# A change to a kernel

A Trainium2 kernel in raw Bass. Each change is traced through the code before it is run; then its result is given, and at the end why.

## The inputs

From the reference program:

~~~python
kernel_name = 'mk_conv_seq_d2_conv_nhwc128_r2_6e53fd'
~~~

The reference program's inputs, by name, type and shape:

~~~text
x: float32 [1, 256, 256, 64]
L0_conv_mask: float32 [1, 256, 256]
L0_conv_ln_w: float32 [64]
L0_conv_ln_b: float32 [64]
L0_conv_W_ap: float32 [64, 64]
L0_conv_b_ap: float32 [64]
L0_conv_W_ag: float32 [64, 64]
L0_conv_b_ag: float32 [64]
L0_conv_W_bp: float32 [64, 64]
L0_conv_b_bp: float32 [64]
L0_conv_W_bg: float32 [64, 64]
L0_conv_b_bg: float32 [64]
L0_conv_W_z: float32 [64, 64]
L0_conv_b_z: float32 [64]
L1_conv_ln1_w: float32 [64]
L1_conv_ln1_b: float32 [64]
L1_conv_left1: float32 [64, 64]
L1_conv_left2: float32 [64, 64]
L1_conv_right1: float32 [64, 64]
L1_conv_right2: float32 [64, 64]
L1_conv_ln2_w: float32 [64]
L1_conv_ln2_b: float32 [64]
L1_conv_out_w: float32 [64, 64]
L1_conv_gate: float32 [64, 64]
~~~

## The kernel

This version passes the check below. Parts that the changes do not touch are left out, as marked.

~~~python
from contextlib import ExitStack
import concourse.bass as bass
from concourse import mybir
F32 = mybir.dt.float32
BF16 = mybir.dt.bfloat16
ALU = mybir.AluOpType
ACT = mybir.ActivationFunctionType
P = 128
C = 64
N = 256
HALVES = N // P
EPS = 1e-5
COLS = 8
STEPS = P // COLS
GRP = 16
GROUPS = P // GRP
CHUNKS = HALVES * GROUPS
UNROLL = 4
LAG = 4
CG = 8
START = 4
def after(step):
    return START + 1 + step
SEGMENTS = [
    dict(norm=("z", 0, 0), gen=None, contract=False),
    dict(norm=("z", 1, 0), gen=None, contract=False),
    dict(norm=("z", 0, 1), gen=(0, "rhs", "col", 0), contract=False),
    dict(norm=("z", 1, 1), gen=(0, "lhs", "row", 0), contract=True),
    dict(norm=("x", 0, 0), gen=(0, "lhs", "row", 1), contract=True),
    dict(norm=("x", 1, 0), gen=(0, "rhs", "col", 1), contract=True),
    dict(norm=("x", 1, 1), gen=(0, "lhs", "row", 0), contract=True),
    dict(norm=("x", 0, 1), gen=(1, "lhs", "row", 1), contract=False),
    dict(norm=None, gen=(1, "rhs", "row", 1), contract=True),
    dict(norm=("p", 1, 1), gen=(1, "rhs", "row", 0), contract=True),
    dict(norm=("p", 1, 0), gen=(1, "lhs", "row", 0), contract=True),
    dict(norm=("p", 0, 0), gen=(1, "rhs", "row", 1), contract=True),
    dict(norm=("p", 0, 1), gen=None, contract=False),
]
X_BASE = 4 * STEPS
P_BASE = 8 * STEPS
GROUPS_C = C // CG
def number_segments():
    m = k = e = rows = cols = 0
    for seg in SEGMENTS:
        seg.update(m0=m, k0=k, e0=e, rows0=rows, cols0=cols)
        m += STEPS if seg["norm"] else 0
        k += CHUNKS if seg["gen"] else 0
        rows += CHUNKS if seg["gen"] and seg["gen"][2] == "row" else 0
        cols += CHUNKS if seg["gen"] and seg["gen"][2] == "col" else 0
        e += GROUPS_C if seg["contract"] else 0
number_segments()
ROUNDS = STEPS // UNROLL
def walk(eng, seg, body, before_tail=None):
    def looking_back(r, j):
        def at(lag):
            back = j < lag
            r1, j1 = (r - 1, j - lag + UNROLL) if back else (r, j - lag)
            if isinstance(r, int) and not 0 <= r1 < ROUNDS:
                return None
            return r1, j1
        return at
    for j in range(UNROLL):
        body(looking_back(0, j))
    with eng.Fori(1, ROUNDS, 1) as r:
        for j in range(UNROLL):
            body(looking_back(r, j))
    if before_tail:
        before_tail()
    if seg["norm"]:
        for j in range(LAG):
            body(looking_back(ROUNDS, j), tail=True)
def number(r, j):
    return UNROLL * r + j
def triangle_layers(nc, x, mask, ln_w, ln_b, W_ap, b_ap, W_ag, b_ag, W_bp, b_bp, W_bg, b_bg,
                    W_z, b_z, ln1_w, ln1_b, left1, left2, right1, right2, ln2_w, ln2_b, out_w,
                    gate, out):
    x3, out3 = x[0], out[0]
    xt_dram = [nc.dram_tensor(f"xt{n}", [HALVES, P, GROUPS, N, GRP], BF16).ap() for n in range(2)]
    x1_dram = nc.dram_tensor("x1", [N, N, C], F32).ap()
    with ExitStack() as ctx:
        def sb(name, shape, dt=F32):
            return ctx.enter_context(nc.sbuf_tensor(name, shape, dt))
        def sem(name):
            return ctx.enter_context(nc.semaphore(name))
        operand = {"lhs": sb("lhs", [P, HALVES, C, P]), "rhs": sb("rhs", [P, HALVES, C, P])}
        quad = sb("quad", [P, P, C])
        chunk = sb("chunk", [P, 2, P * GRP], BF16)
        sig = sb("sig", [P, 2, COLS, C])
        masks = sb("masks", [P, 2, HALVES, N])
        mask_kj, mask_ki = masks[:, 0], masks[:, 1]
        xin = sb("xin", [P, 4, COLS, C])
# ... lines 92 to 94 left out
        xt = sb("xt", [P, 2, GROUPS, GRP, GRP], BF16)
# ... lines 96 to 113 left out
        banks = [ctx.enter_context(nc.psum_tensor(f"bank{n}", [P, 2, 512], F32)) for n in range(2)]
        ps_t = ctx.enter_context(nc.psum_tensor("ps_t", [P, COLS // 2, P], F32))
        ps_w = ctx.enter_context(nc.psum_tensor("ps_w", [P, COLS, C], F32))
        ps_x = ctx.enter_context(nc.psum_tensor("ps_x", [P, 2, COLS, P], BF16))
# ... lines 118 to 124 left out
        x_stored = [sem(f"x_stored{n}") for n in range(4)]
        chunk_landed = [sem(f"chunk_landed{n}") for n in range(2)]
        cols_landed, gchunk_landed = sem("cols_landed"), sem("gchunk_landed")
        cols_spread, gate_spread = sem("cols_spread"), sem("gate_spread")
        xt_stored = [sem(f"xt_stored{n}") for n in range(2)]
# ... lines 130 to 132 left out
        x_turned, xt_done = sem("x_turned"), sem("xt_done")
        projected, gated, masked, made = sem("projected"), sem("gated"), sem("masked"), sem("made")
        contracted, quad_done = sem("contracted"), sem("quad_done")
        paired, turned, turned_out = sem("paired"), sem("turned"), sem("turned_out")
        mixed, added = sem("mixed"), sem("added")
        gate_mm, gate_sig, scaled, summed = (sem("gate_mm"), sem("gate_sig"), sem("scaled"),
                                             sem("summed"))
        scratch = quad[:, :, :].rearrange("p j c -> p (j c)")
        at = [0]
        def temp(rows, width):
            at[0] += width
            return scratch[0:rows, at[0] - width:at[0]]
# ... lines 145 to 161 left out
        def column(v):
            return v.rearrange("(c a) -> c a", a=1)
        def row(v):
            return v.rearrange("(a c) -> a c", a=1)
        loads = []
        for n, (dst, wg, wv, bg, bv, layer) in enumerate(sets):
# ... lines 168 to 180 left out
        LOADED = 16 * (len(loads) + len(loads_diag))
        block = ctx.enter_context(nc.Block())
        @block.sync
        def _(sp):
            for s in x_stored:
                sp.sem_inc(s, 16)
            for dst, src in loads:
                sp.dma_start(dst, src).then_inc(loaded, 16)
            sp.wait_ge(zeroed, 1)
            for dst, src in loads_diag:
                sp.dma_start(dst, src).then_inc(loaded, 16)
            def load_x(seg, r, j):
                kind, rh, ch = seg["norm"]
                m = seg["m0"] + number(r, j)
                if kind != "p":
                    sp.wait_ge(centred, after(m - 4))
                if kind != "z":
                    sp.wait_ge(x_stored[j], 16 * (r + (seg["m0"] - X_BASE) // 4 + 1))
                src = (x1_dram if kind == "p" else x3)
                sp.dma_start(xin[:, j], src[rh * P:(rh + 1) * P, bass.ds(ch * P + COLS * number(r, j), COLS), :]
                             ).then_inc(x_landed[j], 16)
            def load_chunk(seg, r, j):
                layer, _, kind, half = seg["gen"]
                group, other = 2 * r + j // 2, j % 2
                buf = chunk[:, j % 2 if kind == "row" else 0]
                if kind == "col" and not (isinstance(r, int) and (r, j) == (0, 0)):
                    sp.wait_ge(cols_spread, after(seg["cols0"] + number(r, j) - 1))
                else:
                    sp.wait_ge(projected, after(2 * (seg["k0"] + number(r, j) - 2) + 1))
                if kind == "row":
                    src = xt_dram[layer][half, :, bass.ds(group, 1), other * P:(other + 1) * P, :]
                    dst = buf.rearrange("p (g j r) -> p g j r", g=1, r=GRP)
                else:
                    src = xt_dram[layer][other, :, :, bass.ds(half * P + GRP * group, GRP), :]
                    dst = buf.rearrange("p (g j r) -> p g j r", g=GROUPS, r=GRP)
                sp.dma_start(dst, src).then_inc(chunk_landed[j % 2] if kind == "row" else cols_landed,
                                                16)
            def load_gate(seg, r, j):
                _, rh, ch = seg["norm"]
                sp.wait_ge(gate_spread, after((seg["m0"] - P_BASE) // 2 + 2 * r + j // 2 - 1))
                sp.dma_start(gchunk.rearrange("p (g j r) -> p g j r", g=GROUPS, r=GRP),
                             xt_dram[1][rh, :, :, bass.ds(ch * P + COLS * number(r, j), GRP), :]
                             ).then_inc(gchunk_landed, 16)
            def store_x(seg, r, j):
                kind, rh, ch = seg["norm"]
                m = seg["m0"] + number(r, j)
                if kind == "x":
                    sp.wait_ge(added, after(m - X_BASE))
                    dst = x1_dram
                else:
                    sp.wait_ge(summed, after(m - P_BASE))
                    dst = out3
                sp.dma_start(dst[rh * P:(rh + 1) * P, bass.ds(ch * P + COLS * number(r, j), COLS), :],
                             xin[:, j]).then_inc(x_stored[j], 16)
            def store_xt(seg, r, j):
                kind, rh, ch = seg["norm"]
                sp.wait_ge(xt_done, after(seg["m0"] + number(r, j)))
                sp.dma_start(xt_dram[kind == "x"][rh, :, :, bass.ds(ch * P + COLS * UNROLL * r + COLS * (j - 1), GRP), :],
                             xt[:, j // 2]).then_inc(xt_stored[j // 2], 16)
            def wait_stored(seg):
                pairs = min(seg["m0"], P_BASE) // 4
                if pairs:
                    for n in range(2):
                        sp.wait_ge(xt_stored[n], 16 * pairs)
                if seg["m0"] > X_BASE:
                    for n in range(4):
                        sp.wait_ge(x_stored[n], 16 + 16 * (seg["m0"] - X_BASE) // 4)
            for n, seg in enumerate(SEGMENTS):
                wait_stored(seg)
                if n and SEGMENTS[n - 1]["gen"] and SEGMENTS[n - 1]["gen"][2] == "col":
                    sp.wait_ge(projected, after(2 * seg["k0"] - 1))
                def body(at, tail=False, seg=seg):
                    if seg["gen"] and at(0):
                        load_chunk(seg, *at(0))
                    if not seg["norm"]:
                        return
                    kind = seg["norm"][0]
                    if kind == "p" and at(0) and at(0)[1] % 2 == 0:
                        load_gate(seg, *at(0))
                    if kind == "p" and at(4):
                        store_x(seg, *at(4))
                    if at(0):
                        load_x(seg, *at(0))
                    if kind == "x" and at(2):
                        store_x(seg, *at(2))
                    if kind != "p" and at(4) and at(4)[1] % 2 == 1:
                        store_xt(seg, *at(4))
                walk(sp, seg, body)
            for n in range(4):
                sp.wait_ge(x_stored[n], 16 + 16 * (3 * 4 * STEPS - X_BASE) // 4)
        @block.gpsimd
        def _(pool):
            g = nc.gpsimd
            for s in (centred, masked, summed, var_done):
                pool.sem_inc(s, START)
            g.memset(ident[:, :], 0.0).then_inc(idents, 1)
            for n in range(2):
# ... lines 278 to 280 left out
            g.memset(eps[:, :], EPS)
            g.memset(ones_b[:, :], 1.0)
            pool.wait_ge(idents, 1)
            g.affine_select(out=ident[:, :], in_=ident[:, :], compare_op=ALU.not_equal, fill=1.0,
                            base=0, pattern=[[-1, P]], channel_multiplier=1).then_inc(idents, 1)
            pool.wait_ge(ready, 1)
            def mask_gate(seg, r, j):
                layer, op, kind, half = seg["gen"]
                group, other = 2 * r + j // 2, j % 2
                table = mask_ki if kind == "row" else mask_kj
                for s in range(2):
                    pool.wait_ge(gated, after(2 * (seg["k0"] + number(r, j)) + s))
                    col = half * P + GRP * group + COLS * s
                    m8 = table[:, other, bass.ds(col, COLS)].unsqueeze(2)
                    g.tensor_tensor(sig[:, s], sig[:, s], m8.broadcast_to([P, COLS, C]),
                                    ALU.mult).then_inc(masked, 1)
            def centre(seg, r, j):
                kind = seg["norm"][0]
                m, h = seg["m0"] + number(r, j), j % 2
                pool.wait_ge(stats_done, after(m))
                if kind == "p":
                    pool.wait_ge(turned, after(m - X_BASE - 2))
                else:
                    pool.wait_ge(low_done, after(m - 2))
                use_pow = not sqrt_on_act(seg)
                lo = 0 if kind == "p" else 1
                if kind == "p":
                    src = quad[:, bass.ds(COLS * number(r, j), COLS), :]
                else:
                    src = xin[:, j]
                last = g.tensor_tensor(xc[:, h, :, lo:], src[:, :, lo:],
                                       stats[:, h, :, 1:2].broadcast_to([P, COLS, C - lo]),
                                       ALU.subtract)
                if use_pow:
                    g.tensor_scalar(var[:, h], stats[:, h, :, 2], 1.0 / C, EPS, ALU.mult,
                                    ALU.add).then_inc(var_done, 1)
                    pool.wait_ge(var_done, after(m - POW_BASE))
                    last = g.tensor_tensor(rstd[:, h], var[:, h], minus_half[:, :], ALU.pow)
                last.then_inc(centred, 1)
            def add_residual(seg, r, j):
                m, h = seg["m0"] + number(r, j), j % 2
                pool.wait_ge(scaled, after(m - P_BASE))
                pool.wait_ge(x_landed[j], landed(seg, r))
                g.tensor_tensor(xin[:, j], xin[:, j], gt[:, h], ALU.add).then_inc(summed, 1)
            for seg in SEGMENTS:
                def gen_part(r, j, seg=seg):
                    if seg["gen"] and seg["gen"][0] == 0:
                        mask_gate(seg, r, j)
                def body(at, tail=False, seg=seg):
                    if at(1) and not tail:
                        gen_part(*at(1))
                    if not seg["norm"]:
                        return
                    if at(1):
                        centre(seg, *at(1))
                    if seg["norm"][0] == "p" and at(4):
                        add_residual(seg, *at(4))
                walk(pool, seg, body, before_tail=lambda: gen_part(ROUNDS - 1, UNROLL - 1))
        @block.scalar
        def _(act):
            a = nc.scalar
            for s in (std_done, high_done, gated, quad_done, paired, turned_out, gate_sig):
                act.sem_inc(s, START)
            act.wait_ge(ready, 1)
            def gates(seg, r, j):
                for s in range(2):
                    n = 2 * (seg["k0"] + number(r, j)) + s
                    act.wait_ge(projected, after(n))
                    act.wait_ge(made, after(n - 2))
                    v = banks[s][:, :, :].rearrange("p b (t c) -> p (b t) c", c=2 * C)
                    a.activation(sig[:, s], v[:, :, 0:C], ACT.Sigmoid).then_inc(gated, 1)
            def std(seg, r, j):
                m, h = seg["m0"] + number(r, j), j % 2
                act.wait_ge(stats_done, after(m))
                act.wait_ge(normed, after(m - 2))
                a.activation(var[:, h], stats[:, h, :, 2], ACT.Sqrt, scale=1.0 / C,
                             bias=eps[:, :]).then_inc(std_done, 1)
            def high(seg, r, j):
                m, h = seg["m0"] + number(r, j), j % 2
                act.wait_ge(normed, after(m))
                act.wait_ge(x_turned, after(m - 2))
                a.activation(split[:, h, :, 0, 1:], xc[:, h, :, 1:], ACT.Copy
                             ).then_inc(high_done, 1)
            def pair_up(seg, r, j):
                o = seg["m0"] - X_BASE + number(r, j)
                act.wait_ge(mixed, after(o - 1))
                a.activation(opair[:, :, :].rearrange("p a (b c) -> p (a b) c", c=C),
                             quad[:, bass.ds(COLS * number(r, j), COLS), :], ACT.Copy).then_inc(paired, 1)
            def turn_out(seg, r, j):
                o = seg["m0"] - X_BASE + number(r, j)
                act.wait_ge(turned, after(o))
                if seg["norm"][0] == "x":
                    a.activation(opair[:, :, :], ps_t[:, :, :], ACT.Copy).then_inc(turned_out, 1)
                else:
                    act.wait_ge(mixed, after(o - 1))
                    a.activation(opair[:, :, :], ps_t[:, :, :], ACT.Identity, scale=ln2[:, 0:1],
                                 bias=ln2[:, 1:2]).then_inc(turned_out, 1)
            def gate_out(seg, r, j):
                n, h = seg["m0"] - P_BASE + number(r, j), j % 2
                act.wait_ge(gate_mm, after(n))
                act.wait_ge(summed, after(n - 2))
                a.activation(gt[:, h], ps_g.rearrange("p t c -> p (t c)").rearrange("p (t c) -> p t c", c=C),
                             ACT.Sigmoid).then_inc(gate_sig, 1)
            for seg in SEGMENTS:
                kind = seg["norm"] and seg["norm"][0]
                if kind == "x":
                    act.wait_ge(quad_done, after(seg["e0"] - 1))
                if kind == "p":
                    act.wait_ge(x_turned, after(P_BASE - 1))
                def gen_part(r, j, seg=seg):
                    if seg["gen"]:
                        gates(seg, r, j)
                def body(at, tail=False, seg=seg, kind=kind):
                    if kind == "x" and at(0):
                        pair_up(seg, *at(0))
                    if at(1) and not tail:
                        gen_part(*at(1))
                    if kind == "x" and at(0):
                        turn_out(seg, *at(0))
                    if sqrt_on_act(seg) and at(1):
                        std(seg, *at(1))
                    if kind in ("z", "x") and at(2):
                        high(seg, *at(2))
                    if kind == "p" and at(2):
                        turn_out(seg, *at(2))
                    if kind == "p" and at(3):
                        gate_out(seg, *at(3))
                def quadrant(seg=seg, gen_part=gen_part, kind=kind):
                    gen_part(ROUNDS - 1, UNROLL - 1)
                    if not seg["contract"]:
                        return
                    if kind == "p":
                        act.wait_ge(centred, after(seg["m0"] + STEPS - 1))
                    if seg["e0"] == 4 * GROUPS_C:
                        pass
                    for e in range(seg["e0"], seg["e0"] + GROUPS_C):
                        act.wait_ge(contracted, after(e))
                        c0 = (e - seg["e0"]) * CG
                        a.activation(quad[:, :, c0:c0 + CG],
                                     banks[e % 2][:, :, :].rearrange("p b (c j) -> p j (b c)", j=P),
                                     ACT.Copy).then_inc(quad_done, 1)
                walk(act, seg, body, before_tail=quadrant)
        @block.vector
        def _(dve):
            v = nc.vector
            for s in (stats_done, rstd_done, normed, low_done, xt_done, made, added, scaled,
                      cols_spread, gate_spread):
                dve.sem_inc(s, START)
            chain = [0]
            def link(ins):
                chain[0] += 1
                ins.then_inc(prep_v, 1)
                dve.wait_ge(prep_v, chain[0])
            for h in range(2):
                v.memset(split[:, h, :, 0, 0:1], 1.0)
# ... lines 436 to 439 left out
            link(v.memset(bz_rows[:, :], 0.0))
            dve.wait_ge(idents, 2)
            v.tensor_copy(ident_b[:, :], ident[:, :])
            for h in range(2):
                last = v.tensor_copy(fold[:, h * C + 1:(h + 1) * C], ident[0:C, 1:C])
            link(last)
            for h in range(2):
                v.memset(fold[0:1, h * C + 1:(h + 1) * C], -1.0)
            dve.wait_ge(loaded, LOADED)
            for n in range(2):
                v.tensor_copy(put_bias[n][:, 0:1], norm_b[n])
# ... lines 451 to 453 left out
            PREPARED = chain[0]
# ... lines 455 to 459 left out
            for n in range(3):
                v.tensor_copy(bz_rows[32 * n:32 * n + 1, :], bz_part[n][32 * n:32 * n + 1, :])
            dve.wait_ge(prep_pe, 1)
            for n, s in enumerate(sets):
                w = C if s[2] is None else 2 * C
# ... lines 465 to 472 left out
            last.then_inc(ready, 1)
            def spread(dst, src):
                return v.tensor_copy(dst.rearrange("p (j g r) -> p j g r", g=GROUPS, r=GRP),
                                     src.rearrange("p (g j r) -> p j g r", g=GROUPS, r=GRP))
            def spread_cols(seg, r, j):
                c = seg["cols0"] + number(r, j)
                dve.wait_ge(cols_landed, 16 * (c + 1))
                dve.wait_ge(projected, after(2 * (seg["k0"] + number(r, j) - 1) + 1))
                spread(chunk[:, 1], chunk[:, 0]).then_inc(cols_spread, 1)
            def spread_gate(seg, r, j):
                w = (seg["m0"] - P_BASE) // 2 + 2 * r + j // 2
                dve.wait_ge(gchunk_landed, 16 * (w + 1))
                dve.wait_ge(gate_mm, after(2 * w - 3))
                spread(gspread[j // 2], gchunk).then_inc(gate_spread, 1)
            def make(seg, r, j):
                layer, op, kind, half = seg["gen"]
                group, other = 2 * r + j // 2, j % 2
                for s in range(2):
                    dve.wait_ge(masked if layer == 0 else gated, after(2 * (seg["k0"] + number(r, j)) + s))
                    dst = operand[op][:, other, :, bass.ds(GRP * group + COLS * s, COLS)]
                    ps = banks[s][:, :, :].rearrange("p b (t c) -> p c (b t)", c=2 * C)
                    v.tensor_tensor(dst, ps[:, C:2 * C, :], sig[:, s].rearrange("p t c -> p c t"),
                                    ALU.mult).then_inc(made, 1)
            def statistics(seg, r, j):
                kind = seg["norm"][0]
                m, h = seg["m0"] + number(r, j), j % 2
                dve.wait_ge(centred, after(m - 2))
                if kind == "z":
                    dve.wait_ge(x_landed[j], landed(seg, r))
                if kind == "x":
                    dve.wait_ge(added, after(m - X_BASE))
                for c in range(0, COLS, 2):
                    if kind == "p":
                        src = quad[:, bass.ds(COLS * number(r, j) + c, 2), :]
                    else:
                        src = xin[:, j, c:c + 2, :]
                    last = v.bn_stats(stats[:, h, c:c + 2, :].rearrange("p a s -> p (a s)"),
                                      src.rearrange("p a c -> p c a"))
                last.then_inc(stats_done, 1)
            def add(seg, r, j):
                dve.wait_ge(mixed, after(seg["m0"] - X_BASE + number(r, j)))
                dve.wait_ge(x_landed[j], landed(seg, r))
                v.tensor_tensor(xin[:, j], xin[:, j], ps_w[:, :, :], ALU.add).then_inc(added, 1)
            def normalise(seg, r, j):
                m, h = seg["m0"] + number(r, j), j % 2
                dve.wait_ge(centred, after(m))
                if sqrt_on_act(seg):
                    dve.wait_ge(std_done, after(m))
                    v.reciprocal(rstd[:, h], var[:, h]).then_inc(rstd_done, 1)
                    dve.wait_ge(rstd_done, after(m))
                lo = 0 if seg["norm"][0] == "p" else 1
                v.tensor_tensor(xc[:, h, :, lo:], xc[:, h, :, lo:],
                                rstd[:, h].unsqueeze(2).broadcast_to([P, COLS, C - lo]),
                                ALU.mult).then_inc(normed, 1)
            def low(seg, r, j):
                m, h = seg["m0"] + number(r, j), j % 2
                dve.wait_ge(high_done, after(m))
                v.tensor_tensor(split[:, h, :, 1, 1:], xc[:, h, :, 1:], split[:, h, :, 0, 1:],
                                ALU.subtract).then_inc(low_done, 1)
            def xt_out(seg, r, j):
                m, h = seg["m0"] + number(r, j), j % 2
                dve.wait_ge(x_turned, after(m))
                if not (isinstance(m, int) and m < 4):
                    dve.wait_ge(xt_stored[j // 2], 16 * (seg["m0"] // 4 + r))
                v.tensor_copy(xt[:, j // 2, :, COLS * h:COLS * (h + 1), :].rearrange("p g j r -> p j g r"),
                              ps_x[:, h].rearrange("p j (g r) -> p j g r", r=GRP)).then_inc(xt_done, 1)
            def scale(seg, r, j):
                n, h = seg["m0"] - P_BASE + number(r, j), j % 2
                dve.wait_ge(gate_sig, after(n))
                dve.wait_ge(mixed, after(seg["m0"] - X_BASE + number(r, j)))
                v.tensor_tensor(gt[:, h], ps_w[:, :, :], gt[:, h], ALU.mult).then_inc(scaled, 1)
            for seg in SEGMENTS:
                kind = seg["norm"] and seg["norm"][0]
                if seg["e0"]:
                    dve.wait_ge(contracted, after(seg["e0"] - 1))
                    if kind == "p":
                        dve.wait_ge(quad_done, after(seg["e0"] - 1))
                def gen_part(r, j, seg=seg):
                    if seg["gen"]:
                        make(seg, r, j)
                def body(at, tail=False, seg=seg, kind=kind):
                    if seg["gen"] and seg["gen"][2] == "col" and at(0):
                        spread_cols(seg, *at(0))
                    if at(1) and not tail:
                        gen_part(*at(1))
                    if kind == "p" and at(1) and at(1)[1] % 2 == 0:
                        spread_gate(seg, *at(1))
                    if kind == "x" and at(0):
                        add(seg, *at(0))
                    if kind and at(0):
                        statistics(seg, *at(0))
                    if kind and at(1):
                        normalise(seg, *at(1))
                    if kind in ("z", "x"):
                        if at(2):
                            low(seg, *at(2))
                        if at(4):
                            xt_out(seg, *at(4))
                    if kind == "p" and at(3):
                        scale(seg, *at(3))
                walk(dve, seg, body, before_tail=lambda: gen_part(ROUNDS - 1, UNROLL - 1))
        @block.tensor
        def _(pe):
            mm = nc.tensor.matmul
            for s in (x_turned, projected, contracted, turned, mixed, gate_mm):
                pe.sem_inc(s, START)
            PREPARED = 4
            pe.wait_ge(prep_v, PREPARED)
            pe.wait_ge(loaded, LOADED)
            for n, s in enumerate(sets):
                w = C if s[2] is None else 2 * C
                dst = prep_ps[n][:, 0:w]
                mm(dst, fold, scaled_w[n], start=True, stop=False)
                mm(dst, put_bias[s[5]], raw[n], start=False, stop=s[3] is None)
                if s[3] is not None:
                    mm(dst, ident[0:1, :], bias_row[n], start=False, stop=True)
            for kh in range(HALVES):
                for ih in range(HALVES):
# ... lines 591 to 594 left out
            def project(seg, r, j, s):
# ... lines 596 to 599 left out
                if s == 0 and kind == "col":
                    pe.wait_ge(cols_spread, after(seg["cols0"] + number(r, j)))
                pe.wait_ge(made, after(2 * k + s - 2))
                w = (w_lhs if op == "lhs" else w_rhs)[layer]
                ps = banks[s][:, :, :].rearrange("p b (t c) -> p (b t) c", c=2 * C)
                for n in range(COLS):
# ... lines 606 to 611 left out
                    last = mm(ps[:, n, :], x_vec, w[:, 1, :], start=False, stop=True)
                last.then_inc(projected, 1)
            def contract(seg):
                pe.wait_ge(made, after(2 * (seg["k0"] + CHUNKS) - 1))
                for e in range(seg["e0"], seg["e0"] + GROUPS_C):
                    pe.wait_ge(quad_done, after(e - 2))
                    for n in range(CG):
                        c = (e - seg["e0"]) * CG + n
                        dst = banks[e % 2][:, :, :].rearrange("p b (c j) -> p (b c) j", j=P)[:, n]
                        for kh in range(HALVES):
                            last = mm(dst, operand["lhs"][:, kh, c, :], operand["rhs"][:, kh, c, :],
                                      start=kh == 0, stop=kh == HALVES - 1)
                    last.then_inc(contracted, 1)
            def turn(seg, r, j):
                o = seg["m0"] - X_BASE + number(r, j)
                pe.wait_ge(turned_out, after(o - 1))
                if seg["norm"][0] == "x":
                    pe.wait_ge(paired, after(o))
                    src = opair[:, :, :]
                else:
                    pe.wait_ge(normed, after(seg["m0"] + number(r, j)))
                    src = xc[:, j % 2].rearrange("p (a b) c -> p a (b c)", b=2)
                for n in range(COLS // 2):
                    last = nc.tensor.transpose(ps_t[:, n, :], src[:, n, :], ident[:, :])
                last.then_inc(turned, 1)
            def mix(seg, r, j):
                o = seg["m0"] - X_BASE + number(r, j)
                pe.wait_ge(turned_out, after(o))
                if seg["norm"][0] == "x":
                    layer = 0
                    pe.wait_ge(added, after(o - 1))
                    mm(ps_w[:, :, :], ones_b[:, :],
                       bz_rows[:, :].unsqueeze(1).broadcast_to([P, COLS, C]), start=True, stop=True)
# ... lines 645 to 652 left out
            def turn_x(seg, r, j):
                m, h = seg["m0"] + number(r, j), j % 2
                pe.wait_ge(low_done, after(m))
                pe.wait_ge(xt_done, after(m - 2))
                for n in range(COLS):
                    last = nc.tensor.transpose(ps_x[:, h, n, :],
                                               split[:, h, n].rearrange("p a c -> p (a c)"),
                                               ident_b[:, :])
                last.then_inc(x_turned, 1)
            def gate_product(seg, r, j):
                n, h = seg["m0"] - P_BASE + number(r, j), j % 2
                if h == 0:
                    pe.wait_ge(gate_spread, after((seg["m0"] - P_BASE) // 2 + 2 * r + j // 2))
                pe.wait_ge(gate_sig, after(n - 1))
                g3 = ps_g.rearrange("p t c -> p (t c)").rearrange("p (t c) -> p t c", c=C)
                for c in range(COLS):
                    x_vec = gspread[j // 2].rearrange("p (j r) -> p j r", r=P)[:, COLS * h + c, :]
                    mm(g3[:, c, :], x_vec, w_gate[:, 0, :], start=True, stop=False)
                    last = mm(g3[:, c, :], x_vec, w_gate[:, 1, :], start=False, stop=True)
                last.then_inc(gate_mm, 1)
            for seg in SEGMENTS:
                kind = seg["norm"] and seg["norm"][0]
                if seg["gen"] and seg["e0"]:
                    pe.wait_ge(quad_done, after(seg["e0"] - 1))
                if kind == "p":
                    pe.wait_ge(xt_done, after(P_BASE - 1))
                def body(at, tail=False, seg=seg, kind=kind):
                    if kind == "x" and at(0):
                        turn(seg, *at(0))
                    if kind == "p" and at(2):
                        turn(seg, *at(2))
                    if seg["gen"] and at(0):
                        project(seg, *at(0), 0)
                    if kind == "x" and at(0):
                        mix(seg, *at(0))
                    if kind == "p" and at(2):
                        gate_product(seg, *at(2))
                    if seg["gen"] and at(0):
                        project(seg, *at(0), 1)
                    if kind == "p" and at(2):
                        mix(seg, *at(2))
                    if kind in ("z", "x") and at(3):
                        turn_x(seg, *at(3))
                walk(pe, seg, body,
                     before_tail=lambda: contract(seg) if seg["contract"] else None)
SQRT_STEPS = sum(STEPS for s in SEGMENTS if s["norm"] and s["norm"][0] == "z" and not s["gen"])
POW_BASE = SQRT_STEPS
def sqrt_on_act(seg):
    return bool(seg["norm"]) and seg["norm"][0] == "z" and not seg["gen"]
def landed(seg, r):
    return 16 * (seg["m0"] // 4 + r + 1)
_INS = ['x', 'L0_conv_mask', 'L0_conv_ln_w', 'L0_conv_ln_b', 'L0_conv_W_ap', 'L0_conv_b_ap',
# ... lines 705 to 708 left out
_OUTS = [((1, 256, 256, 64), 'float32')]
def kernel(**inputs):
# ... lines 711 to 716 left out
    for name in _INS:
        a = _np.ascontiguousarray(inputs[name])
        arrays[f"in_{name}_dram"] = a
        args.append(nc.dram_tensor(f"in_{name}_dram", a.shape, _mybir.dt.from_np(a.dtype), kind="ExternalInput").ap())
    for i, (shape, dtype) in enumerate(_OUTS):
        dt = _mybir.dt.from_np(_np.dtype(dtype))
        args.append(nc.dram_tensor(f"out_{i}_dram", shape, dt, kind="ExternalOutput").ap())
# ... lines 724 to 728 left out
~~~

## The check

Each version is built for the chip and then run in the instruction-level simulator with its race detector on. The run must end, and the outputs must be finite and agree with the reference within bounds. A version can fail by a data race, a semaphore race, a deadlock, NaN or inf, wrong values, a read of memory that it has not written, or a refusal by the build. The simulator fills memory that was never written with NaN and refuses most reads of bytes that still belong to an earlier tile. The race detector takes semaphore waits and drains, with what follows from them, as order. Queue order serves between TensorE's matmuls and transposes, except in the row-tile case below; on another engine it does not order a compute instruction's write after an earlier compute instruction's read, whatever the distance. It also counts as data races, when nothing orders them, two engines on one PSUM bank and 32-partition quadrant, reads included; two matmuls from different row tiles of one tiling mode into one bank and quadrant; and two Pool instructions in which different Q7 cores both read or both write the same 16 partitions, the cores being counted from each operand's start partition. A wait on an engine's compute instruction covers its earlier compute instructions. Most reads of SBUF or PSUM bytes last written under another tensor's name are refused, padding included.

## Change 1, to the kernel above

~~~diff
--- before.py
+++ after.py
@@ -50,20 +50,23 @@
         e += GROUPS_C if seg["contract"] else 0
 number_segments()
 ROUNDS = STEPS // UNROLL
-def walk(eng, seg, body, before_tail=None):
+def walk(eng, seg, body, before_tail=None, ahead=False):
     def looking_back(r, j):
         def at(lag):
-            back = j < lag
-            r1, j1 = (r - 1, j - lag + UNROLL) if back else (r, j - lag)
+            over = (j - lag) // UNROLL
+            r1, j1 = r + over, j - lag - UNROLL * over
             if isinstance(r, int) and not 0 <= r1 < ROUNDS:
                 return None
             return r1, j1
         return at
     for j in range(UNROLL):
         body(looking_back(0, j))
-    with eng.Fori(1, ROUNDS, 1) as r:
+    with eng.Fori(1, ROUNDS - ahead, 1) as r:
         for j in range(UNROLL):
             body(looking_back(r, j))
+    if ahead:
+        for j in range(UNROLL):
+            body(looking_back(ROUNDS - 1, j))
     if before_tail:
         before_tail()
     if seg["norm"]:
@@ -207,6 +210,8 @@
                     sp.wait_ge(cols_spread, after(seg["cols0"] + number(r, j) - 1))
                 else:
                     sp.wait_ge(projected, after(2 * (seg["k0"] + number(r, j) - 2) + 1))
+                    if isinstance(r, int) and (r, j) == (0, 0):
+                        sp.wait_ge(cols_spread, after(seg["cols0"] - 1))
                 if kind == "row":
                     src = xt_dram[layer][half, :, bass.ds(group, 1), other * P:(other + 1) * P, :]
                     dst = buf.rearrange("p (g j r) -> p g j r", g=1, r=GRP)
@@ -222,21 +227,10 @@
                              xt_dram[1][rh, :, :, bass.ds(ch * P + COLS * number(r, j), GRP), :]
                              ).then_inc(gchunk_landed, 16)
             def store_x(seg, r, j):
-                kind, rh, ch = seg["norm"]
-                m = seg["m0"] + number(r, j)
-                if kind == "x":
-                    sp.wait_ge(added, after(m - X_BASE))
-                    dst = x1_dram
-                else:
-                    sp.wait_ge(summed, after(m - P_BASE))
-                    dst = out3
-                sp.dma_start(dst[rh * P:(rh + 1) * P, bass.ds(ch * P + COLS * number(r, j), COLS), :],
+                _, rh, ch = seg["norm"]
+                sp.wait_ge(added, after(seg["m0"] + number(r, j) - X_BASE))
+                sp.dma_start(x1_dram[rh * P:(rh + 1) * P, bass.ds(ch * P + COLS * number(r, j), COLS), :],
                              xin[:, j]).then_inc(x_stored[j], 16)
-            def store_xt(seg, r, j):
-                kind, rh, ch = seg["norm"]
-                sp.wait_ge(xt_done, after(seg["m0"] + number(r, j)))
-                sp.dma_start(xt_dram[kind == "x"][rh, :, :, bass.ds(ch * P + COLS * UNROLL * r + COLS * (j - 1), GRP), :],
-                             xt[:, j // 2]).then_inc(xt_stored[j // 2], 16)
             def wait_stored(seg):
                 pairs = min(seg["m0"], P_BASE) // 4
                 if pairs:
@@ -245,27 +239,30 @@
                 if seg["m0"] > X_BASE:
                     for n in range(4):
                         sp.wait_ge(x_stored[n], 16 + 16 * (seg["m0"] - X_BASE) // 4)
+            def load_step(seg, r, j):
+                if seg["gen"]:
+                    load_chunk(seg, r, j)
+                if seg["norm"] and seg["norm"][0] == "p" and j % 2 == 0:
+                    load_gate(seg, r, j)
+                if seg["norm"] and seg["norm"][0] != "p":
+                    load_x(seg, r, j)
+            load_step(SEGMENTS[0], 0, 0)
             for n, seg in enumerate(SEGMENTS):
-                wait_stored(seg)
-                if n and SEGMENTS[n - 1]["gen"] and SEGMENTS[n - 1]["gen"][2] == "col":
-                    sp.wait_ge(projected, after(2 * seg["k0"] - 1))
-                def body(at, tail=False, seg=seg):
-                    if seg["gen"] and at(0):
-                        load_chunk(seg, *at(0))
-                    if not seg["norm"]:
-                        return
-                    kind = seg["norm"][0]
-                    if kind == "p" and at(0) and at(0)[1] % 2 == 0:
-                        load_gate(seg, *at(0))
-                    if kind == "p" and at(4):
-                        store_x(seg, *at(4))
-                    if at(0):
-                        load_x(seg, *at(0))
+                kind = seg["norm"] and seg["norm"][0]
+                def body(at, tail=False, seg=seg, kind=kind):
+                    if at(-1) and not tail:
+                        load_step(seg, *at(-1))
+                    if kind == "p" and at(2):
+                        load_x(seg, *at(2))
                     if kind == "x" and at(2):
                         store_x(seg, *at(2))
-                    if kind != "p" and at(4) and at(4)[1] % 2 == 1:
-                        store_xt(seg, *at(4))
-                walk(sp, seg, body)
+                def next_start():
+                    if n + 1 < len(SEGMENTS):
+                        wait_stored(seg)
+                        load_step(SEGMENTS[n + 1], 0, 0)
+                walk(sp, seg, body, before_tail=next_start, ahead=True)
+                if n + 1 < len(SEGMENTS):
+                    wait_stored(SEGMENTS[n + 1])
             for n in range(4):
                 sp.wait_ge(x_stored[n], 16 + 16 * (3 * 4 * STEPS - X_BASE) // 4)
         @block.gpsimd
@@ -284,16 +281,14 @@
             g.affine_select(out=ident[:, :], in_=ident[:, :], compare_op=ALU.not_equal, fill=1.0,
                             base=0, pattern=[[-1, P]], channel_multiplier=1).then_inc(idents, 1)
             pool.wait_ge(ready, 1)
-            def mask_gate(seg, r, j):
+            def mask_gate(seg, r, j, s):
                 layer, op, kind, half = seg["gen"]
                 group, other = 2 * r + j // 2, j % 2
                 table = mask_ki if kind == "row" else mask_kj
-                for s in range(2):
-                    pool.wait_ge(gated, after(2 * (seg["k0"] + number(r, j)) + s))
-                    col = half * P + GRP * group + COLS * s
-                    m8 = table[:, other, bass.ds(col, COLS)].unsqueeze(2)
-                    g.tensor_tensor(sig[:, s], sig[:, s], m8.broadcast_to([P, COLS, C]),
-                                    ALU.mult).then_inc(masked, 1)
+                pool.wait_ge(gated, after(2 * (seg["k0"] + number(r, j)) + s))
+                m8 = table[:, other, bass.ds(half * P + GRP * group + COLS * s, COLS)].unsqueeze(2)
+                g.tensor_tensor(sig[:, s], sig[:, s], m8.broadcast_to([P, COLS, C]),
+                                ALU.mult).then_inc(masked, 1)
             def centre(seg, r, j):
                 kind = seg["norm"][0]
                 m, h = seg["m0"] + number(r, j), j % 2
@@ -323,32 +318,32 @@
                 pool.wait_ge(x_landed[j], landed(seg, r))
                 g.tensor_tensor(xin[:, j], xin[:, j], gt[:, h], ALU.add).then_inc(summed, 1)
             for seg in SEGMENTS:
-                def gen_part(r, j, seg=seg):
-                    if seg["gen"] and seg["gen"][0] == 0:
-                        mask_gate(seg, r, j)
-                def body(at, tail=False, seg=seg):
-                    if at(1) and not tail:
-                        gen_part(*at(1))
-                    if not seg["norm"]:
-                        return
-                    if at(1):
+                masks_gates = seg["gen"] and seg["gen"][0] == 0
+                def body(at, tail=False, seg=seg, masks_gates=masks_gates):
+                    if seg["norm"] and seg["norm"][0] == "p" and at(4):
+                        add_residual(seg, *at(4))
+                    if masks_gates and at(1) and not tail:
+                        mask_gate(seg, *at(1), 1)
+                    if masks_gates and at(0):
+                        mask_gate(seg, *at(0), 0)
+                    if seg["norm"] and at(1):
                         centre(seg, *at(1))
-                    if seg["norm"][0] == "p" and at(4):
-                        add_residual(seg, *at(4))
-                walk(pool, seg, body, before_tail=lambda: gen_part(ROUNDS - 1, UNROLL - 1))
+                def last_mask():
+                    if masks_gates:
+                        mask_gate(seg, ROUNDS - 1, UNROLL - 1, 1)
+                walk(pool, seg, body, before_tail=last_mask)
         @block.scalar
         def _(act):
             a = nc.scalar
             for s in (std_done, high_done, gated, quad_done, paired, turned_out, gate_sig):
                 act.sem_inc(s, START)
             act.wait_ge(ready, 1)
-            def gates(seg, r, j):
-                for s in range(2):
-                    n = 2 * (seg["k0"] + number(r, j)) + s
-                    act.wait_ge(projected, after(n))
-                    act.wait_ge(made, after(n - 2))
-                    v = banks[s][:, :, :].rearrange("p b (t c) -> p (b t) c", c=2 * C)
-                    a.activation(sig[:, s], v[:, :, 0:C], ACT.Sigmoid).then_inc(gated, 1)
+            def gates(seg, r, j, s):
+                n = 2 * (seg["k0"] + number(r, j)) + s
+                act.wait_ge(projected, after(n))
+                act.wait_ge(made, after(n - 2))
+                v = banks[s][:, :, :].rearrange("p b (t c) -> p (b t) c", c=2 * C)
+                a.activation(sig[:, s], v[:, :, 0:C], ACT.Sigmoid).then_inc(gated, 1)
             def std(seg, r, j):
                 m, h = seg["m0"] + number(r, j), j % 2
                 act.wait_ge(stats_done, after(m))
@@ -375,6 +370,16 @@
                     act.wait_ge(mixed, after(o - 1))
                     a.activation(opair[:, :, :], ps_t[:, :, :], ACT.Identity, scale=ln2[:, 0:1],
                                  bias=ln2[:, 1:2]).then_inc(turned_out, 1)
+            def store_xt(seg, r, j):
+                kind, rh, ch = seg["norm"]
+                act.wait_ge(xt_done, after(seg["m0"] + number(r, j)))
+                act.dma_start(xt_dram[kind == "x"][rh, :, :, bass.ds(ch * P + COLS * UNROLL * r + COLS * (j - 1), GRP), :],
+                             xt[:, j // 2]).then_inc(xt_stored[j // 2], 16)
+            def store_out(seg, r, j):
+                _, rh, ch = seg["norm"]
+                act.wait_ge(summed, after(seg["m0"] + number(r, j) - P_BASE))
+                act.dma_start(out3[rh * P:(rh + 1) * P, bass.ds(ch * P + COLS * number(r, j), COLS), :],
+                              xin[:, j]).then_inc(x_stored[j], 16)
             def gate_out(seg, r, j):
                 n, h = seg["m0"] - P_BASE + number(r, j), j % 2
                 act.wait_ge(gate_mm, after(n))
@@ -387,32 +392,34 @@
                     act.wait_ge(quad_done, after(seg["e0"] - 1))
                 if kind == "p":
                     act.wait_ge(x_turned, after(P_BASE - 1))
-                def gen_part(r, j, seg=seg):
-                    if seg["gen"]:
-                        gates(seg, r, j)
                 def body(at, tail=False, seg=seg, kind=kind):
                     if kind == "x" and at(0):
                         pair_up(seg, *at(0))
-                    if at(1) and not tail:
-                        gen_part(*at(1))
+                    if seg["gen"] and at(1) and not tail:
+                        gates(seg, *at(1), 1)
                     if kind == "x" and at(0):
                         turn_out(seg, *at(0))
+                    if seg["gen"] and at(0):
+                        gates(seg, *at(0), 0)
                     if sqrt_on_act(seg) and at(1):
                         std(seg, *at(1))
                     if kind in ("z", "x") and at(2):
                         high(seg, *at(2))
+                    if kind in ("z", "x") and at(4) and at(4)[1] % 2 == 1:
+                        store_xt(seg, *at(4))
                     if kind == "p" and at(2):
                         turn_out(seg, *at(2))
                     if kind == "p" and at(3):
                         gate_out(seg, *at(3))
-                def quadrant(seg=seg, gen_part=gen_part, kind=kind):
-                    gen_part(ROUNDS - 1, UNROLL - 1)
+                    if kind == "p" and at(4):
+                        store_out(seg, *at(4))
+                def quadrant(seg=seg, kind=kind):
+                    if seg["gen"]:
+                        gates(seg, ROUNDS - 1, UNROLL - 1, 1)
                     if not seg["contract"]:
                         return
                     if kind == "p":
                         act.wait_ge(centred, after(seg["m0"] + STEPS - 1))
-                    if seg["e0"] == 4 * GROUPS_C:
-                        pass
                     for e in range(seg["e0"], seg["e0"] + GROUPS_C):
                         act.wait_ge(contracted, after(e))
                         c0 = (e - seg["e0"]) * CG
@@ -484,15 +491,14 @@
                 dve.wait_ge(gchunk_landed, 16 * (w + 1))
                 dve.wait_ge(gate_mm, after(2 * w - 3))
                 spread(gspread[j // 2], gchunk).then_inc(gate_spread, 1)
-            def make(seg, r, j):
+            def make(seg, r, j, s):
                 layer, op, kind, half = seg["gen"]
                 group, other = 2 * r + j // 2, j % 2
-                for s in range(2):
-                    dve.wait_ge(masked if layer == 0 else gated, after(2 * (seg["k0"] + number(r, j)) + s))
-                    dst = operand[op][:, other, :, bass.ds(GRP * group + COLS * s, COLS)]
-                    ps = banks[s][:, :, :].rearrange("p b (t c) -> p c (b t)", c=2 * C)
-                    v.tensor_tensor(dst, ps[:, C:2 * C, :], sig[:, s].rearrange("p t c -> p c t"),
-                                    ALU.mult).then_inc(made, 1)
+                dve.wait_ge(masked if layer == 0 else gated, after(2 * (seg["k0"] + number(r, j)) + s))
+                dst = operand[op][:, other, :, bass.ds(GRP * group + COLS * s, COLS)]
+                ps = banks[s][:, :, :].rearrange("p b (t c) -> p c (b t)", c=2 * C)
+                v.tensor_tensor(dst, ps[:, C:2 * C, :], sig[:, s].rearrange("p t c -> p c t"),
+                                ALU.mult).then_inc(made, 1)
             def statistics(seg, r, j):
                 kind = seg["norm"][0]
                 m, h = seg["m0"] + number(r, j), j % 2
@@ -547,30 +553,32 @@
                     dve.wait_ge(contracted, after(seg["e0"] - 1))
                     if kind == "p":
                         dve.wait_ge(quad_done, after(seg["e0"] - 1))
-                def gen_part(r, j, seg=seg):
-                    if seg["gen"]:
-                        make(seg, r, j)
                 def body(at, tail=False, seg=seg, kind=kind):
+                    if kind in ("z", "x") and at(4):
+                        xt_out(seg, *at(4))
                     if seg["gen"] and seg["gen"][2] == "col" and at(0):
                         spread_cols(seg, *at(0))
-                    if at(1) and not tail:
-                        gen_part(*at(1))
                     if kind == "p" and at(1) and at(1)[1] % 2 == 0:
                         spread_gate(seg, *at(1))
+                    if seg["gen"] and at(1) and not tail:
+                        make(seg, *at(1), 1)
+                    if kind and kind != "x" and at(0):
+                        statistics(seg, *at(0))
+                    if kind in ("z", "x") and at(2):
+                        low(seg, *at(2))
+                    if seg["gen"] and at(0):
+                        make(seg, *at(0), 0)
                     if kind == "x" and at(0):
                         add(seg, *at(0))
-                    if kind and at(0):
                         statistics(seg, *at(0))
+                    if kind == "p" and at(3):
+                        scale(seg, *at(3))
                     if kind and at(1):
                         normalise(seg, *at(1))
-                    if kind in ("z", "x"):
-                        if at(2):
-                            low(seg, *at(2))
-                        if at(4):
-                            xt_out(seg, *at(4))
-                    if kind == "p" and at(3):
-                        scale(seg, *at(3))
-                walk(dve, seg, body, before_tail=lambda: gen_part(ROUNDS - 1, UNROLL - 1))
+                def last_make():
+                    if seg["gen"]:
+                        make(seg, ROUNDS - 1, UNROLL - 1, 1)
+                walk(dve, seg, body, before_tail=last_make)
         @block.tensor
         def _(pe):
             mm = nc.tensor.matmul
~~~

### Trace

1. Hunks in order.
- `walk`: `at` now accepts negative lags; `ahead=True` shortens `Fori` to (1, 3) and peels r=3.
- `load_chunk`: (0,0) also waits on `cols_spread`. `chunk[:,0]`.
- SP: `store_xt` and the output store leave. `load_step` runs one step ahead; step 0 of the next segment is loaded in `before_tail`. For "p", `load_x` runs at lag 2. The `projected, after(2*k0-1)` wait at segment start is gone. Touches `xin`, `chunk`, `gchunk`, `xt_dram`, `x1_dram`.
- Pool: `mask_gate` split by s (s=1 at lag 1, s=0 at lag 0); `add_residual` comes first. `sig`, `masked`.
- ACT: `gates` split likewise; gains the DMAs `store_xt` and `store_out`. `xt_stored`, `x_stored`.
- DVE: `make` split; `xt_out` first, `low` earlier, `scale` before `normalise`.

2. `walk` arithmetic. STEPS=16, ROUNDS=4. Lag 1, j=0: over=-1, j1=3. Lag 4: over=-1, j1=j. Lag -1, j=3: over=1, giving (r+1, 0). SP performs r=0, r=1,2 in the loop, then r=3, where j=3 gives r1=4 and None. Steps 1..15 are loaded once each and step 0 by `next_start` or the initial call. In the tail `at(-1)` and `at(0)` are None. Counts hold.

3. Is a DRAM chunk read before it is stored? `next_start` calls `wait_stored(seg)`, covering all segments before the current one, then loads only chunk (0,0), whose `other` is 0.
- Seg 2 (col 0) reads rh0,ch0: seg 0, covered by the wait in seg 1 (16*4).
- Seg 3 reads rh0,ch0. Seg 4 reads rh1,ch0: seg 1. Seg 5 (col 1) reads rh0,ch1: seg 2. Seg 6 reads rh0,ch0.
- Seg 7 (layer 1, row 1) reads rh1,ch0: seg 5; seg 6's wait is 16*24, segs 0 to 5. Seg 8 reads the same part; seg 9 reads rh0,ch0: seg 4.
- The first gate load reads x(1,1), seg 6, after seg 8's wait of 16*32.
Chunk (0,1) follows `wait_stored(SEGMENTS[n + 1])` after the walk: in seg 3 it reads rh0,ch1 of seg 2, covered. No early read.

4. `x1_dram` reads by "p" start at step 2 of seg 9, after `x_stored` >= 16+16*64/4 = 272 = 16+4*64. Final value 16+16*128/4 = 528 = 16+8*64. Both agree.

5. Does dropping the `projected` wait after a col segment open a race on `chunk`? Seg 3: load (0,0) writes `chunk[:,0]`, last read by spread 15; the new line waits `cols_spread, after(16-1)`. Load (0,1) writes `chunk[:,1]` and waits `projected, after(2*(k0-1)+1)`, the last col projection. Closed. Row to col at seg 5 (k0=48): the load of buffer 0 waits for projection 46, which read it; spread into buffer 1 waits for projection 47. For seg 2 the waits are at or below START.

6. `xin` slots. In an "x" segment, step t loads t+1 and waits `x_stored` for t-3, whose store was issued at lag 2 in step t-1. At the segment end, load 0 of the next segment needs store 12, issued at step 14; loads 2 and 3 come after tail stores 14 and 15. In "p", step t loads t-2, needing store t-6, issued by ACT at step t-2. `store_out` waits `summed`. x_stored gets increments from two queues, but each slot's next store depends on `x_landed`, whose load waited for the previous store. No two increments compete.

7. `xt`: `xt_out` waits `16*(m0//4 + r)`, the preceding store into that buffer, issued by ACT at step (m-3)+4 = m+1 when j=0, while DVE runs `xt_out` at m+4. The store waits `xt_done` of the odd step, which covers the even one. Ordered, and one DMA in flight per semaphore. The Trainium skill's DMA page places plain copies from ACT on HWDGE, so the new issuer is legal.

8. Numbering of `gated`, `masked`, `made`: step 0 gives (0,0); step 1 gives (0,1),(1,0); step 15 gives (14,1),(15,0); `before_tail` gives (15,1). Sequence 2k+s is kept on all three engines. `not tail` stops a second (15,1).

9. PSUM banks: `project(t,0)` waits made(t-1,0); `gates(t,0)` waits projected(t,0); `make(t,0)` waits masked or gated. PE, ACT and DVE take `banks[s]` in turn. `sig[:, s]` rewriting waits `made, after(n-2)`. No collision.

10. Deadlock in "z"/"x"? DVE at t: `xt_out(t-4)` needs turn_x at PE step t-1. `make(t-1,1)` needs gates at ACT t, behind `pair_up(t)`, which needs mixed(t-1) from PE t-1. `low(t-2)` needs high at ACT t, behind `turn_out(t)` and `gates(t,0)`; these need PE turn(t) and project(t,0), which waits made(t-1,0), already done. For col, spread(t) precedes on DVE. `add(t)` needs mix(t), which needs turned_out(t). `normalise(t-1)` needs Pool centre(t-1), behind mask(t,0), fed by gates(t,0). Acyclic. ACT `store_xt(t-4)` needs only DVE's first action of step t.

11. "p" at t: PE gate_product(t-2) needs gate_sig(t-3), ACT step t, behind `gates(t,0)` and `turn_out(t-2)`; those need project(t,0), turn(t-2) and mixed(t-3), all earlier on PE. gate_out(t-3) needs summed(t-5), Pool step t-1. `scale(t-3)` needs mixed(t-3) and gate_sig(t-3), neither depending on `normalise(t-1)`. add_residual(t-4) needs scaled at DVE t-1 and `x_landed` at SP t-2. SP's gate load at t needs the previous spread, at the latest DVE step t, which needs gate_mm(t-4). Acyclic. The wait in `mix` for "p" is partly left out; its place in the order is unchanged.

12. Segment ends. Quadrant in "p": ACT waits centred(15), Pool tail j=0, behind add_residual(12), which needs scaled(12) at DVE step 15, gate_sig(12) at ACT step 15, and load 12 at SP step 14. All precede `before_tail`. Contract needs made(15,1), supplied by `last_make` and `last_mask` from gates at the head of `quadrant`. No cycle.

13. Do the reorderings lose an implied order? `stats[:,h]` is read by ACT `std(m-2)`; `statistics(m)` still follows `normalise(m-2)`, which waited `std_done`. `rstd` rewriting waits low_done(m-2), after normalise(m-2). `xc` at m=128: stats_done(128) covers low(126), earlier on DVE. Same-engine reads after writes: `added` before `statistics`, `high_done` before `low`. All held.

14. `gchunk`: each load waits gate_spread(w-1), including the early one at a segment end, where the last spread occurs in DVE step 15. `gspread` is guarded by `gate_mm, after(2*w-3)`. Closed.

15. Weighing: the riskiest new access is the early chunk load across segment borders, closed by `wait_stored(seg)` and the added `cols_spread` wait. No fault was found; the remainder lies in left-out lines. A pass is forecast.

Verdict before the run: it passes the check (chance of passing: 88 in 100).

### Result

The version passed the check.

## Why change 1 passed

A near version deadlocked:

~~~text
DeadlockException: Deadlock detected!
simulate(): machine quiescent with 6 timeline(s) still parked — deadlock:
  Core 0: ACT waits for PE, PE waits for SP, SP waits for ACT.
  The program has branches, so an instruction said to be still to come may never run.
  Core 0: ACT is stuck at I-5074 (RegisterAlu, just before kernel.py:346): projected (Sem132) is 78 and must be >= 79. PE I-12437 (Matmult, kernel.py:620) adds 1 on each pass of its loop, and PE is stuck in that loop at I-18422; 119 more instructions would add to it.
[cut]
~~~

From that version to this one:

~~~diff
--- before.py
+++ after.py
@@ -255,6 +255,6 @@
                     if kind == "p" and at(2):
                         load_x(seg, *at(2))
-                    if kind == "x" and at(3):
-                        store_x(seg, *at(3))
+                    if kind == "x" and at(2):
+                        store_x(seg, *at(2))
                 def next_start():
                     if n + 1 < len(SEGMENTS):
~~~

The tightest place is SP's order in an "x" segment. At step t it first runs `load_step(seg, *at(-1))`, whose `load_x` waits `x_stored[j]` for step t-3's store into the same slot. SP issues that store itself, so it must be issued before that wait. `if kind == "x" and at(2): store_x(...)` issues it at the end of step t-1.

The near version had `at(3)`. Store 0 then comes in step 3, behind `load_x` of step 4, which waits for store 0. SP parks on its own later instruction.

The message fits the first "x" segment, k0 = 32. SP has loaded chunk 4 but never reaches chunk 5. `projected` is 78 = 4 + 74, so both halves of steps 0 to 4 are done. ACT needs 79 = 5 + 74, and 74 = 2*(32 + 5): `gates` of step 5, s = 0. PE waits for SP, likely for chunk 5; that wait line is left out. "SP waits for ACT" likely names `store_out`, which also adds to `x_stored` but only in later "p" segments. The message does not print SP's wait.

The deciding rule comes from the code: SP runs its stream in order, so a wait ahead of the only instruction that can meet it never ends. That the change lacks other hangs rests on the passing run.

On a chip. No chip run of this version is shown, and a pass in the simulator leaves that open.

The trace in hindsight. The forecast was right. Step 6 decided it: "step t loads t+1 and waits `x_stored` for t-3, whose store was issued at lag 2 in step t-1" is exactly the margin of one step that the near version lost. Recounted, the thresholds 272 and 528, the `xt_stored` counts 16*24 and 16*32, and the lags in steps 10 to 12 agree with the code. Step 13 is incomplete: `rstd` waits `low_done` only in "z" and "x" segments, while in "p" `centre` waits `turned` for m-2, and from the third "p" step on that `turn` waited `normed`; for the first two, `stats_done` covers the earlier `normalise` on DVE. Step 11 left part of `mix` to unprinted lines and said so; the wait on `chunk_landed` inside `project` is also left out. The pass settles both doubts for the simulator only.

To carry over. When a queue's loads are moved a step ahead of its stores through the same ring of slots, check that the store which frees the slot is issued earlier on that queue than the load that waits for it. With 4 slots and the load of t+1 placed first in step t, store t-3 must already be issued by step t-1.
